# A change to a kernel

A Trainium2 kernel in Tile. Each change is traced through the code before it is run; then its result is given, and at the end why.

## The inputs

From the reference program:

~~~python
kernel_name = 'mk_conv_seq_d4_conv_nchw192_4d2840'
~~~

The reference program's inputs, by name, type and shape:

~~~text
x: float32 [4, 192, 64, 64]
L0_conv_gamma1: float32 [192]
L0_conv_beta1: float32 [192]
L0_conv_gamma2: float32 [192]
L0_conv_beta2: float32 [192]
L0_conv_temperature: float32 [6, 1, 1]
L0_conv_w_qkv: float32 [576, 192]
L0_conv_w_proj: float32 [192, 192]
L0_conv_w_p: float32 [18, 192, 3, 3]
L0_conv_b_p: float32 [18]
L0_conv_w_d: float32 [192, 192, 3, 3]
L0_conv_w_fc1: float32 [192, 768]
L0_conv_b_fc1: float32 [768]
L0_conv_w_fc2: float32 [768, 192]
L0_conv_b_fc2: float32 [192]
L1_conv_g_w: float32 [96, 192]
L1_conv_g_b: float32 [96]
L1_conv_theta_w: float32 [96, 192]
L1_conv_theta_b: float32 [96]
L1_conv_phi_w: float32 [96, 192]
L1_conv_phi_b: float32 [96]
L1_conv_W_w: float32 [192, 96]
L1_conv_W_b: float32 [192]
L2_conv_n1g: float32 [192]
L2_conv_n1b: float32 [192]
L2_conv_qkv_w: float32 [576, 192]
L2_conv_qkv_b: float32 [576]
L2_conv_temp: float32 [6, 1, 1]
L2_conv_rpb: float32 [225, 6]
L2_conv_proj_w: float32 [192, 192]
L2_conv_proj_b: float32 [192]
L2_conv_hft_w: float32 [192, 1, 3, 3]
L2_conv_hft_b: float32 [192]
L2_conv_n2g: float32 [192]
L2_conv_n2b: float32 [192]
L2_conv_fc1_w: float32 [768, 192]
L2_conv_fc1_b: float32 [768]
L2_conv_sgn_g: float32 [384]
L2_conv_sgn_b: float32 [384]
L2_conv_sg_w: float32 [384, 1, 3, 3]
L2_conv_sg_b: float32 [384]
L2_conv_fc2_w: float32 [192, 384]
L2_conv_fc2_b: float32 [192]
L3_conv_w1: float32 [48, 192]
L3_conv_gamma: float32 [48]
L3_conv_beta: float32 [48]
L3_conv_running_mean: float32 [48]
L3_conv_running_var: float32 [48]
L3_conv_w2: float32 [1728, 48]
L3_conv_b2: float32 [1728]
L3_conv_bias: float32 [192]
~~~

## The kernel

This version passes the check below. Parts that the changes do not touch are left out, as marked.

~~~python
from contextlib import ExitStack
import numpy as np
import concourse.bass as bass
import concourse.tile as tile
from concourse import mybir
from concourse.masks import make_identity
from concourse._compat import with_exitstack
F32 = mybir.dt.float32
I32 = mybir.dt.int32
AF = mybir.ActivationFunctionType
ALU = mybir.AluOpType
AX = mybir.AxisListType
PSUM = bass.MemoryType.PSUM
DRAM = bass.MemoryType.DRAM
B, C, H, W = 4, 192, 64, 64
HW = H * W
P = 96
NCH = 8
CN = HW // NCH
HEADS = 6
NEG = -1.0e30
WP = 66
NT = 33
XNW = WP * WP + 4
MID = WP + 1
TROWS = 35 * 128
RING = 11
GATHER_STEPS = NT * 9 + 12
TAPS = [(0, 1), (2, 3), (4, 5), (6, 7), (8,)]
QN, G, EXTRA = 256, 4, 2
NQ, NG = HW // QN, HW // 128 // G
WS, STRIDE, PAD = 8, 6, 3
NWIN = 11
SW = STRIDE * NWIN + 2
WG = 4
# ... lines 36 to 48 left out
def conv_seq_kernel(ctx: ExitStack, tc: tile.TileContext, a, out: bass.AP):
    nc = tc.nc
    big = ctx.enter_context(tc.tile_pool(name="big", bufs=2))
    wpool = ctx.enter_context(tc.tile_pool(name="weights", bufs=1))
    stats = ctx.enter_context(tc.tile_pool(name="stats", bufs=2))
    dram = ctx.enter_context(tc.tile_pool(name="tables", bufs=1, space=DRAM))
# ... lines 55 to 62 left out
    V = {}
    at = 0
    for name, n in _V96:
        V[name] = v96[:, at : at + 2 * n].rearrange("p (k n) -> p k n", k=2)
        at += 2 * n
    for name in _V96_ONE:
        V[name] = v96[:, at : at + 1]
# ... lines 70 to 72 left out
    at = 0
    for name, m, n in _V128:
        V[name] = v128[:, at : at + m * n].rearrange("p (m n) -> p m n", m=m)
# ... lines 76 to 91 left out
    bias = const([128, 3, 2, WS * WS], "bias")
    N1 = 2 * WS - 1
    with tc.tile_pool(name="rpb", bufs=1) as rp:
# ... lines 95 to 107 left out
    ident = const([128, 128], "ident")
# ... lines 109 to 111 left out
    mean384 = const([128, 128], "mean384")
# ... lines 113 to 132 left out
    for c in range(0, 32, HEADS):
        n = min(HEADS, 32 - c)
        nc.sync.dma_start(out=sel6[P : P + HEADS, c : c + n], in_=ident[0:HEADS, 0:n])
    def folded(name, gamma, beta, bias_):
        n = a[name].shape[1]
        to = dram.tile([P, 2, n], F32, tag=f"scaled_{name}", name=f"scaled_{name}")
        b2 = const([128, n // 128], f"bias_{name}")
        with tc.tile_pool(name="fold", bufs=1) as fp, tc.tile_pool(name="foldps", bufs=1, space=PSUM) as pp:
            w = fp.tile([P, 2, n], F32, tag="w", name=f"w_{name}")
            nc.sync.dma_start(out=w, in_=a[name].rearrange("(k p) n -> p k n", p=P))
            p = pp.tile([128, n // 128], F32, tag="p", name=f"p_{name}")
# ... lines 144 to 148 left out
            nc.vector.tensor_tensor(b2, p, bias_.rearrange("p m n -> p (m n)"), ALU.add)
            for k in range(2):
                nc.vector.tensor_scalar_mul(w[:, k, :], w[:, k, :], gamma[:, k])
            nc.sync.dma_start(out=to, in_=w)
        return to, b2
    fc1_dram, fc1_bias = folded("fc1", V["l0_g2"], V["l0_b2"], V["l0_bfc1"])
    fc1b_dram, fc1b_bias = folded("fc1T", V["l2_n2g"], V["l2_n2b"], V["l2_fc1b"])
    with tc.tile_pool(name="foldq", bufs=1, space=PSUM) as pp:
        p = pp.tile([128, 2, 512], F32, tag="p", name="p_qkv")
        n = 3 * C // 2
        for u in range(2):
            for k in range(2):
                nc.tensor.matmul(
                    p[P : P + 1, u, 0:n], lhsT=V["l2_n1b"][:, k], rhs=qkvT[:P, k, bass.ts(u, n)], start=k == 0, stop=k == 1
                )
        row = qkvT[P : P + 1, 1, :].rearrange("p (u n) -> p u n", u=2)
        nc.vector.tensor_tensor(row, row, p[P : P + 1, :, 0:n], ALU.add)
        for k in range(2):
            nc.vector.tensor_scalar_mul(qkvT[:P, k, :], qkvT[:P, k, :], V["l2_n1g"][:, k])
    def diagonals(name, w, m, taps, pool):
        p = w.shape[0]
        t = pool.tile([p, m, len(taps), p], F32, tag=f"diag_{name}", name=f"diag_{name}")
        for k in range(m):
            for j, tap in enumerate(taps):
                nc.gpsimd.tensor_scalar_mul(t[:, k, j, :], ident[:p, :p], w[:, k, tap : tap + 1])
        return t
    outb = const([P, 2], "outb")
    with tc.tile_pool(name="outb", bufs=1, space=PSUM) as pp:
        p = pp.tile([P, 2], F32, tag="outb", name="pob")
        for h in range(2):
            nc.tensor.matmul(p[:, h : h + 1], lhsT=wW[:, bass.ts(h, P)], rhs=V["l1_gb"], start=True, stop=True)
        nc.vector.tensor_tensor(outb, p, V["l1_Wb"].rearrange("p k n -> p (k n)"), ALU.add)
    tables = []
    with tc.tile_pool(name="zero", bufs=1) as zp:
        zero = zp.tile([128, 4 * C], F32, tag="zero", name="zero")
        nc.gpsimd.memset(zero, 0.0)
        for i in range(2):
            t = dram.tile([TROWS, 4 * C], F32, tag=f"table{i}", name=f"table{i}")
            first, last = 2 * WP + 2, WP + 1 + NT * 128
            nc.sync.dma_start(out=t[0:128], in_=zero)
            nc.sync.dma_start(out=t[128:first], in_=zero[: first - 128])
            nc.sync.dma_start(out=t[last : last + 128], in_=zero)
            nc.sync.dma_start(out=t[last + 128 : TROWS], in_=zero[: TROWS - last - 128])
            tables.append(t)
    xn_drams = [dram.tile([P, 2, XNW], F32, tag=f"xnd{i}", name=f"xnd{i}") for i in range(2)]
    x_drams = [dram.tile([P, 2, HW], F32, tag=f"xd{i}", name=f"xd{i}") for i in range(2)]
    def variances(pv, sq, mean):
        m, n = sq.shape[1:]
        for k in range(m):
            for j in range(4):
                nc.tensor.matmul(
                    pv[32 * j : 32 * j + 32, :], lhsT=mean[:, 0:32], rhs=sq[:, k, bass.ts(j, n // 4)],
                    start=k == 0, stop=k == m - 1,
                )
# ... lines 203 to 207 left out
    MEAN, DIFFERENCE, SQUARE, VARIANCE, INVERSE = range(5)
    def layer_norm_steps(src, n, dst, sb, ps, name, affine=None, rows=None, tag="v", bufs=2, own=""):
        pm = ps.tile([128, 512], F32, tag="n", name=f"pm_{name}")[:P, :n]
        for k in range(2):
            nc.tensor.matmul(pm, lhsT=mean192, rhs=src[:, k, :], start=k == 0, stop=k == 1)
        yield MEAN
        d = sb.tile([P, 2, 512], F32, tag=f"ln_d{own}", name=f"d_{name}", bufs=bufs)[:, :, :n]
        dst = d if dst is None else dst
        nc.vector.tensor_tensor(d, src, pm.unsqueeze(1).to_broadcast([P, 2, n]), ALU.subtract)
        yield DIFFERENCE
        sq = sb.tile([P, 2, 512], F32, tag=f"ln_sq{own}", name=f"sq_{name}")[:, :, :n]
        nc.scalar.activation(sq, d, AF.Square)
        yield SQUARE
        pv = ps.tile([128, 512], F32, tag=tag, name=f"pv_{name}", bufs=1)[:, 0 : n // 4]
        variances(pv, sq, mean192)
        r = sb.tile([128, 128], F32, tag="ln_r", name=f"r_{name}", bufs=2)[:, 0 : n // 4]
        nc.scalar.activation(r, pv, AF.Sqrt, bias=eps)
        yield VARIANCE
        nc.vector.reciprocal(r, r)
        yield INVERSE
        pb = spread_quarters(r, n, P, ps, name)
        for k in range(2):
            of, to, r = d[:, k, :], dst[:, k] if rows else dst[:, k, :], pb
            if rows:
                of, r = (t.rearrange("p (r c) -> p r c", r=rows) for t in (of, r))
            if affine is None:
                nc.vector.tensor_tensor(to, of, r, ALU.mult)
            else:
                nc.vector.tensor_tensor(of, of, r, ALU.mult)
                nc.scalar.activation(to, of, AF.Identity, bias=affine[1][:, k], scale=affine[0][:, k])
        return dst
# ... lines 239 to 245 stand in the diff
    def layer_norm(*args, **kw):
# ... lines 247 to 253 stand in the diff
        idx = pool.tile([128, NT, 9], I32, name=f"idx_{b}", tag="idx")
        xn = big.tile([P, 2, XNW], F32, tag="x", name=f"xn_{b}")
        xnv = xn[:, :, 0 : WP * WP].rearrange("p k (r c) -> p k r c", r=WP)
        for k in range(2):
            nc.gpsimd.memset(xn[:, k, 0:MID], 0.0)
            nc.gpsimd.memset(xn[:, k, 65 * WP : XNW], 0.0)
            nc.gpsimd.memset(
                xn[:, k, 2 * WP - 1 : 65 * WP - 1].rearrange("p (r c) -> p r c", c=WP)[:, :, 0:2], 0.0
            )
            nc.gpsimd.memset(xnv[:, k, 64, 65:66], 0.0)
        with ExitStack() as s:
            sb = s.enter_context(tc.tile_pool(name="l0a", bufs=2))
            s1 = s.enter_context(tc.tile_pool(name="l0a1", bufs=1))
            ps = s.enter_context(tc.tile_pool(name="l0aps", bufs=2, space=PSUM))
            for i in range(NCH):
                xi = sb.tile([P, 2, CN], F32, tag="xi", name=f"xi_{b}_{i}")
                nc.sync.dma_start(out=xi, in_=given(b)[:, :, bass.ts(i, CN)])
                layer_norm(
# ... lines 272 to 279 stand in the diff
                nc.sync.dma_start(out=wp[:, k, :, 0:18], in_=a["wp"][P * k : P * k + P])
            bp = s1.tile([128, 1], F32, tag="bp", name=f"bp_{b}")
            nc.gpsimd.memset(bp, 0.0)
            for q in range(4):
                nc.sync.dma_start(out=bp[32 * q : 32 * q + 18, :], in_=a["bp"])
# ... lines 285 to 328 stand in the diff
            nc.vector.tensor_copy(fi, pos)
            nc.vector.tensor_copy(fl, fi)
            nc.vector.tensor_tensor(fr, fl, pos, ALU.is_gt)
            nc.vector.tensor_tensor(fl, fl, fr, ALU.subtract)
            nc.vector.tensor_tensor(fr, pos, fl, ALU.subtract)
            nc.vector.tensor_scalar(pos, fr, -1.0, 1.0, ALU.mult, ALU.add)
            nc.vector.scalar_tensor_tensor(
                fl[:, :, 0:9], fl[:, :, 0:9], float(WP), fl[:, :, 9:18], ALU.mult, ALU.add
            )
            nc.vector.tensor_scalar(idx, fl[:, :, 0:9], float(MID), None, ALU.add)
        return pos, fr, idx
    def gather(b, s, at, m2):
        table = tables[b % len(tables)]
        pos, fr, idx = at
        keep = s.enter_context(tc.tile_pool(name="l0k", bufs=1))
        wkT, wvT, wv, wprojT = (halves(n, keep) for n in ("wkT", "wvT", "wv", "wprojT"))
        def long(name):
            n = a[name].shape[1]
            lo, hi = (keep.tile([128, n], F32, tag=f"{name}_{i}", name=f"{name}_{i}_{b}") for i in range(2))
            nc.sync.dma_start(out=lo, in_=a[name][64:C])
            nc.sync.dma_start(out=hi[64:128], in_=a[name][0:64])
            return lo, hi
        wk_long, wv_long = long("wkT"), long("wvT")
# ... lines 352 to 356 left out
        sb = s.enter_context(tc.tile_pool(name="l0b", bufs=3))
        ps = s.enter_context(tc.tile_pool(name="l0bps", bufs=1, space=PSUM))
# ... lines 359 to 361 left out
        for taps in TAPS:
            acc = [ps.tile([128, 512], F32, tag=f"h{h}", name=f"h{h}_{b}_{taps[0]}") for h in range(2)]
            for t in range(NT):
                e = t * 128 + MID
                xo = sb.tile([128, 2, C], F32, tag="xo", name=f"xo_{b}_{t}_{taps[0]}")
                if len(taps) == 2:
                    tt = sb.tile([128, C], F32, tag="tt", name=f"ti_{b}_{t}_{taps[0]}")
                else:
                    tt = xo[:, 1, :]
                nc.sync.dma_start(out=tt, in_=table[e : e + 128, 3 * C : 4 * C])
                for j, tap in enumerate(taps):
                    gt = ring[:, count % RING]
                    count += 1
                    nc.gpsimd.indirect_dma_start(
                        out=gt.rearrange("p r q c -> p (r q c)"), out_offset=None, in_=table[:, :],
                        in_offset=bass.IndirectOffsetOnAxis(ap=idx[:, t, tap : tap + 1], axis=0),
                    )
                    row = sb.tile([128, 2, C], F32, tag="row", name=f"row_{b}_{t}_{tap}")
                    nc.scalar.activation(row, gt[:, :, 0, :], AF.Copy, scale=pos[:, t, 9 + tap : 10 + tap])
                    nc.vector.scalar_tensor_tensor(
                        row, gt[:, :, 1, :], fr[:, t, 9 + tap : 10 + tap], row, ALU.mult, ALU.add
                    )
                    nc.scalar.activation(xo[:, j, :], row[:, 0, :], AF.Copy, scale=pos[:, t, tap : tap + 1])
                    nc.vector.scalar_tensor_tensor(
                        xo[:, j, :], row[:, 1, :], fr[:, t, tap : tap + 1], xo[:, j, :], ALU.mult, ALU.add
                    )
                    if j + 1 < len(taps):
                        yield
                for m in range(3):
                    nc.tensor.matmul(
                        acc[m // 2][:, bass.ts(m % 2, C)], lhsT=xo.rearrange("p j c -> p (j c)")[:, bass.ts(m, 128)],
                        rhs=tt, start=t == 0 and m % 2 == 0, stop=t == NT - 1, skip_group_check=True,
                    )
                yield
            m = 3 * (taps[0] // 2)
            nc.scalar.copy(hs[:, m : m + 2, :], acc[0][:, 0 : 2 * C].rearrange("p (j c) -> p j c", c=C))
            nc.scalar.copy(hs[:, m + 2, :], acc[1][:, 0:C])
        att = keep.tile([P, 2, P], F32, name=f"att_{b}", tag="att")
        sb = s.enter_context(tc.tile_pool(name="l0c", bufs=1))
        pg = ps.tile([128, 512], F32, tag="h0", name=f"pg_{b}")[:P, 0 : 2 * C].rearrange("p (k o) -> p k o", k=2)
        for c in range(2):
            for m in range(14):
                rows = slice(0, 128 if m < 13 else 64)
                nc.tensor.matmul(
                    pg[:, c, :], lhsT=hs[rows, m, bass.ts(c, P)], rhs=wd[rows, m, :], start=m == 0 and c == 0,
                    stop=m == 13, skip_group_check=True,
                )
            yield
        ts = sb.tile([P, 2, C], F32, tag="ts", name=f"ts_{b}")
        nc.vector.tensor_copy(ts, pg)
        yield
# ... lines 413 to 419 left out
        sq = hs[:P, 0:4, :].rearrange("p (k m) c -> p k m c", k=2)
        for c in range(2):
            pu = ps.tile([128, 512], F32, tag=f"h{c}", name=f"pu_{b}_{c}")[:P, 0 : 2 * C].rearrange("p (m c) -> p m c", m=2)
            for m, (w, split) in enumerate(((wkT, wk_long), (wvT, wv_long))):
# ... lines 424 to 426 left out
                nc.vector.tensor_tensor(sq[:, c, m, :], pu[:, m, :], w[:, c, :], ALU.mult)
            yield
        pn = ps.tile([128, 512], F32, tag="h0", name=f"pn_{b}")[:P, 0:C]
        pv = ps.tile([128, 512], F32, tag="h1", name=f"pv_{b}")[:P, 0:2]
        for c in range(2):
            nc.tensor.matmul(pn, lhsT=ones[:P, :P], rhs=sq[:, c, 0, :], start=c == 0, stop=c == 1)
        for h in range(2):
            for c in range(2):
                nc.tensor.matmul(
                    pv[:, h : h + 1], lhsT=sq[:, c, 1, bass.ts(h, P)], rhs=ones[:P, 0:1], start=c == 0, stop=c == 1
# ... lines 437 to 439 left out
        yield
        for r, p in ((rv, pv), (rk, pn)):
# ... lines 442 to 474 left out
    def mlp0(b, m2, pool, sb, ps):
        fc1, fc2 = halves_of("fc1", fc1_dram, pool), thick("fc2", 6, pool)
        xs, xns, norms = {}, {}, {}
# ... lines 478 to 480 left out
        def load_normalized(i):
            xn = xns[i] = pool.tile([P, 2, 8, WP], F32, tag="xn", name=f"xb_{b}_{i}")
            r = (1 + 8 * i) * WP
            nc.sync.dma_start(out=xn.rearrange("p k r c -> p k (r c)"), in_=xn_drams[b % 2][:, :, r : r + 8 * WP])
        def attend(i):
            x, xn = xs[i], xns.pop(i)
# ... lines 487 to 497 left out
        def norm(i, upto=None):
# ... lines 499 to 555 left out
    def layer1(b, kv, beside):
        ph, gx = kv
        with ExitStack() as s:
            keep = s.enter_context(tc.tile_pool(name="l1", bufs=1))
            sb = s.enter_context(tc.tile_pool(name="l1a", bufs=2))
            ps = s.enter_context(tc.tile_pool(name="l1ps", bufs=2, space=PSUM))
            ps1 = s.enter_context(tc.tile_pool(name="l1ps1", bufs=1, space=PSUM))
            step = 0
            if beside is not None:
                beside = beside(s)
# ... lines 566 to 584 left out
            def score(i, g):
# ... lines 586 to 588 left out
                to = slot(i, g)
# ... lines 590 to 595 left out
            def negated_max(i):
# ... lines 597 to 599 left out
                pt = ps1.tile([128, 2, 128], F32, tag="a", name=f"mt_{b}_{i}")
# ... lines 601 to 659 left out
    def windows(b, oi, load_image):
        inside = slice(PAD, PAD + W)
        with ExitStack() as s:
            sb = s.enter_context(tc.tile_pool(name="l2a", bufs=2))
            s1 = s.enter_context(tc.tile_pool(name="l2a1", bufs=1))
            ps = s.enter_context(tc.tile_pool(name="l2aps", bufs=1, space=PSUM))
            ps2 = s.enter_context(tc.tile_pool(name="l2aps2", bufs=2, space=PSUM))
# ... lines 667 to 679 left out
            given, norms, xws, qws = {}, {}, {}, {}
# ... lines 681 to 684 left out
            def load(wr):
                r0, r1, at = new_rows(wr)
# ... lines 687 to 696 left out
            def shared(wr, i):
                to, of = sets[wr % 2][i], sets[1 - wr % 2][i]
# ... lines 699 to 733 left out
            def scores(wr, g):
                qw, ks = qws[wr], sets[wr % 2][2]
                p = ps.tile([128, 3, 512], F32, tag="s", name=f"s_{b}_{wr}_{g}")
                for w in range(WG):
                    of = min(WG * g + w, NWIN - 1)
                    for h in range(2):
                        for e in range(3):
                            rows = slice(32 * e, 32 * e + 32)
                            at = 128 * (w // 2) + 64 * h
# ... lines 743 to 758 left out
            def exponentials(wr, g, ex):
                nc.scalar.activation(ex, ex, AF.Exp)
                ex = ex.rearrange("p (e u) j -> p e u j", e=3)
                sums = sb.tile([128, WG // 2, HEADS], F32, tag="sums", name=f"es_{b}_{wr}_{g}")
# ... lines 763 to 768 left out
            def turned(wr, g, pair, given):
# ... lines 770 to 772 left out
                pv = ps2.tile([128, 512], F32, tag="a", name=f"v_{b}_{wr}_{g}_{pair}")
# ... lines 774 to 782 left out
                pt = ps2.tile([128, 512], F32, tag="a", name=f"t_{b}_{wr}_{g}_{pair}")
# ... lines 784 to 788 left out
            def outputs(wr, pair, wins, v, et, sums):
                if wins[0] == 0:
                    pos[wr] = ps.tile([128, 2, WS, W], F32, tag="o", name=f"o_{b}_{wr}")
                for i, w in enumerate(wins):
                    c0 = STRIDE * w - PAD
                    d0, d1 = max(0, -c0), min(WS, W - c0)
                    first, last = w == 0, w == NWIN - 1
                    to = pos[wr][:, :, :, c0 + d0 : c0 + d1]
# ... lines 797 to 804 left out
                    nc.tensor.matmul(
                        to[P : P + HEADS, 0], lhsT=sums[:, pair, :], rhs=pixels, start=first, stop=last,
                        skip_group_check=True,
                    )
            def collect(wr):
                top = STRIDE * wr - PAD
                po = pos.pop(wr)
                ot = ots[wr] = sb.tile([P + HEADS, 2, WS, W], F32, tag="ot", name=f"ot_{b}_{wr}")
                nc.scalar.copy(ot[:, 0], po[0 : P + HEADS, 0])
                nc.scalar.copy(ot[:P, 1], po[:P, 1])
                if wr > 0:
                    prev = ots.pop(wr - 1)
                    for of in ((slice(0, P + HEADS), 0), (slice(0, P), 1)):
                        to = ot[of + (slice(0, WS - STRIDE),)]
                        nc.gpsimd.tensor_add(to, to, prev[of + (slice(STRIDE, WS),)])
            def ended(wr):
                top = STRIDE * wr - PAD
                last = top + STRIDE if wr < NWIN - 1 else H
                d0, d1 = max(0, -top), last - top
                return d0, d1, (d1 - d0) * W, (top + d0) * W
            def inverses(wr):
                d0, d1, n, _ = ended(wr)
                q = n // 4
                of = ots[wr][P : P + HEADS, 0, d0:d1, :].rearrange("p r c -> p (r c)")
# ... lines 829 to 835 left out
            def finish(wr, h):
                d0, d1, n, at = ended(wr)
# ... lines 838 to 845 left out
            pos, ots, inv = {}, {}, {}
# ... lines 847 to 902 left out
    def strips(held):
        tiles = {}
        def get(i):
            if i not in tiles:
                t = tiles[i] = held[:, i % held.shape[1]]
                nc.gpsimd.memset(t[:, :, :, 0:1], 0.0)
                nc.gpsimd.memset(t[:, :, :, W + 1 : W + 2], 0.0)
                if i == 0:
                    nc.gpsimd.memset(t[:, :, 0, 1 : W + 1], 0.0)
                if i == NCH - 1:
                    nc.gpsimd.memset(t[:, :, 9, 1 : W + 1], 0.0)
            return tiles[i]
        def share(i):
            if i > 0:
                nc.gpsimd.tensor_copy(get(i - 1)[:, :, 9, 1 : W + 1], get(i)[:, :, 1, 1 : W + 1])
                nc.gpsimd.tensor_copy(get(i)[:, :, 0, 1 : W + 1], get(i - 1)[:, :, 8, 1 : W + 1])
        return get, share
    def depthwise(strip, w, k, diag, taps, acc, ps, name):
        parts = strip.shape[0]
        def src(tap):
            return strip[:, k, tap // 3 : tap // 3 + 8, tap % 3 : tap % 3 + W]
        to = acc.rearrange("p (r c) -> p r c", c=W)
        last = None
        if taps:
            p = ps.tile([128, CN], F32, tag="t", name=name)[:parts]
            for j, tap in enumerate(taps):
                nc.tensor.matmul(p, lhsT=diag[:, k, j, :], rhs=src(tap), start=j == 0, stop=j == len(taps) - 1)
            last = p.rearrange("p (r c) -> p r c", c=W)
        for tap in range(9):
            if tap in taps:
                continue
            if last is None:
                nc.vector.tensor_scalar_mul(to, src(tap), w[:, k, tap : tap + 1])
            else:
                nc.vector.scalar_tensor_tensor(to, src(tap), w[:, k, tap : tap + 1], last, ALU.mult, ALU.add)
            last = to
    def project(b, x, oi, ps, taps):
        with ExitStack() as s:
            sb = s.enter_context(tc.tile_pool(name="l2b", bufs=2))
            s1 = s.enter_context(tc.tile_pool(name="l2b1", bufs=1))
            projT = halves("projT", s1)
            hft_diag = diagonals("hft", V["l2_hftw"], 2, taps, s1) if taps else None
            get, share = strips(s1.tile([P, 3, 2, 10, W + 2], F32, tag="hft", name=f"hft_{b}"))
            prs = {}
            def first(i):
                pr = sb.tile([P, 2, CN], F32, tag="pr", name=f"pr_{b}_{i}", bufs=3)
                prs[i] = pr
                for h in range(2):
                    p = ps.tile([128, CN], F32, tag="h", name=f"pp_{b}_{i}_{h}")[:P]
                    for k in range(2):
                        nc.tensor.matmul(
                            p, lhsT=projT[:, k, bass.ts(h, P)], rhs=oi[:, k, bass.ts(i, CN)], start=k == 0, stop=k == 1
                        )
                    nc.scalar.activation(pr[:, h, :], p, AF.Identity, bias=V["l2_projb"][:, h])
                sums = [pr.rearrange("p k n -> p (k n)").rearrange("p (r c) -> p r c", c=W)]
                for lev in range(3):
                    src = sums[-1]
                    nr, ncol = src.shape[1], src.shape[2]
                    pairs = src.rearrange("p (r e) c -> p e r c", e=2)
                    t = sb.tile([P, nr // 2, ncol], F32, tag=f"pt{lev}", name=f"pt_{b}_{i}_{lev}")
                    nc.vector.tensor_tensor(t, pairs[:, 0], pairs[:, 1], ALU.add)
                    pairs = t.rearrange("p r (c e) -> p e r c", e=2)
                    q = sb.tile([P, nr // 2, ncol // 2], F32, tag=f"pq{lev}", name=f"pq_{b}_{i}_{lev}")
                    nc.vector.tensor_tensor(q, pairs[:, 0], pairs[:, 1], ALU.add)
                    sums.append(q)
                for lev in range(1, 4):
                    nc.vector.tensor_scalar_mul(sums[lev], sums[lev], 0.25**lev)
                for lev in (2, 1):
                    fine = sums[lev].rearrange("p (r e) (c f) -> p e r c f", e=2, f=2)
                    coarse = sums[lev + 1]
                    for e in range(2):
                        nc.vector.tensor_tensor(
                            fine[:, e], fine[:, e], coarse.unsqueeze(3).to_broadcast(list(coarse.shape) + [2]), ALU.add
                        )
                t = get(i)
                for k in range(2):
                    nc.scalar.activation(
                        t[:, k, 1:9, 1 : W + 1], pr[:, k, :].rearrange("p (r c) -> p r c", c=W), AF.Copy, scale=3.0
                    )
                    for e in range(2):
                        to = t[:, k, 1 + e : 9 : 2, 1 : W + 1].rearrange("p r (c f) -> p r c f", f=2)
                        mean = sums[1][:, 4 * k : 4 * k + 4, :]
                        nc.vector.tensor_tensor(to, to, mean.unsqueeze(3).to_broadcast([P, 4, 32, 2]), ALU.subtract)
                share(i)
            def second(i):
                acc = sb.tile([P, 2, CN], F32, tag="acc", name=f"ha_{b}_{i}")
                for k in range(2):
                    depthwise(get(i), V["l2_hftw"], k, hft_diag, taps, acc[:, k, :], ps, f"ht_{b}_{i}_{k}")
                    nc.scalar.activation(acc[:, k, :], acc[:, k, :], AF.Sigmoid, bias=V["l2_hftb"][:, k])
                cols = bass.ts(i, CN)
                nc.vector.tensor_tensor(acc, acc, prs.pop(i), ALU.mult)
                nc.vector.tensor_tensor(x[:, :, cols], x[:, :, cols], acc, ALU.add)
            for i in range(NCH):
                first(i)
                yield 0.5
                if i > 0:
                    second(i - 1)
                    yield 1.0
            second(NCH - 1)
            yield 1.0
    def mlp(b, x, sums, sb, ps, taps):
        with ExitStack() as s:
            s1 = s.enter_context(tc.tile_pool(name="l2c1", bufs=1))
            fc1b, fc2b = halves_of("fc1T", fc1b_dram, s1), thick("fc2T", 3, s1)
# ... lines 1007 to 1013 stand in the diff
                if ms[0] == 3:
                    z1s[i] = s1.tile([128, 3, CN], F32, tag="z1", name=f"z1_{b}_{i}", bufs=3)
                    z2s[i] = s1.tile([128, 3, CN], F32, tag="z2", name=f"z2_{b}_{i}", bufs=2)
                for m in ms:
                    p = ps.tile([128, CN], F32, tag="h", name=f"h2_{b}_{i}_{m}")
                    for k in range(2):
                        nc.tensor.matmul(
                            p, lhsT=fc1b[:, k, bass.ts(m, 128)], rhs=hns[i][:, k, :], start=k == 0, stop=k == 1
                        )
                    nc.scalar.activation(
                        (z1s if m < 3 else z2s)[i][:, m % 3, :], p, AF.Gelu, bias=fc1b_bias[:, m : m + 1]
                    )
            def gate_mean(i):
                p = ps.tile([128, CN], F32, tag="n", name=f"zm_{b}_{i}")
                for m in range(3):
                    nc.tensor.matmul(p, lhsT=mean384, rhs=z2s[i][:, m, :], start=m == 0, stop=m == 2)
# ... lines 1030 to 1040 stand in the diff
                z2 = z2s.pop(i)
                pb = spread_quarters(r.pop(i), CN, 128, ps, f"z_{b}_{i}")
                nc.vector.tensor_tensor(z2, z2, pb.unsqueeze(1).to_broadcast([128, 3, CN]), ALU.mult)
                t = get(i)
                for m in range(3):
                    nc.scalar.activation(
                        t[:, m, 1:9, 1 : W + 1], z2[:, m, :].rearrange("p (r c) -> p r c", c=W), AF.Identity,
                        bias=V["l2_sgnb"][:, m], scale=V["l2_sgng"][:, m],
                    )
                share(i)
            def taps_of(i, m):
                acc = s1.tile([128, CN], F32, tag="acc", name=f"ga_{b}_{i}_{m}", bufs=2)
                depthwise(get(i), V["l2_sgw"], m, gate_diag, taps, acc, ps, f"gt_{b}_{i}_{m}")
                z1 = z1s[i][:, m, :]
                nc.vector.scalar_tensor_tensor(z1, acc, V["l2_sgb"][:, m], z1, ALU.add, ALU.mult)
            def narrow(i):
                z1 = z1s.pop(i)
                for h in range(2):
                    p = ps.tile([128, CN], F32, tag="h", name=f"f2_{b}_{i}_{h}")[:P]
                    for m in range(3):
                        nc.tensor.matmul(p, lhsT=fc2b[:, m, bass.ts(h, P)], rhs=z1[:, m, :], start=m == 0, stop=m == 2)
                    ends.append((i, h, p))
            def end():
                while ends:
                    i, h, p = ends.pop(0)
                    to = x[:, h, bass.ts(i, CN)]
                    nc.vector.scalar_tensor_tensor(
                        to, p, V["l2_fc2b"][:, h], to, ALU.add, ALU.add, accum_out=sums[:, h, i : i + 1]
                    )
            begin(0)
            hns[0] = links(norms.pop(0))
            with tc.manual_schedule():
                for i in range(NCH + 2):
                    gating, norming, last = i < NCH, i + 1 < NCH, i - 2
                    if last >= 0:
                        taps_of(last, 0)
                    end()
                    if gating:
                        widen(i, (3, 4, 5))
                    if norming:
                        begin(i + 1)
                        links(norms[i + 1], MEAN)
# ... lines 1083 to 1115 stand in the diff
            w1T = halves("w1T", s1)
            w2T = s1.tile([48, 4, C], F32, tag="w2T", name=f"w2T_{b}")
            nc.sync.dma_start(out=w2T, in_=a["w2T"][:, 0:4, :])
            mean = s1.tile([P, 2], F32, name=f"mean_{b}", tag="mean")
            nc.vector.tensor_reduce(mean, sums, AX.X, ALU.add)
            nc.vector.tensor_scalar_mul(mean, mean, 1.0 / HW)
            p = ps.tile([128, CN], F32, tag="h", name=f"pt_{b}")[:48, 0:1]
            for k in range(2):
                nc.tensor.matmul(p, lhsT=w1T[:, k, :], rhs=mean[:, k : k + 1], start=k == 0, stop=k == 1)
            gamma, beta, rmean, rvar = (v48[:, i : i + 1] for i in range(4))
            t = s1.tile([48, 2], F32, name=f"t_{b}", tag="t")
            nc.scalar.activation(t[:, 1:2], rvar, AF.Sqrt, bias=eps[:48])
            nc.vector.reciprocal(t[:, 1:2], t[:, 1:2])
            nc.vector.tensor_tensor(t[:, 0:1], p, rmean, ALU.subtract)
            nc.vector.tensor_scalar(t[:, 0:1], t[:, 0:1], gamma, t[:, 1:2], ALU.mult, ALU.mult)
            nc.vector.tensor_scalar(t[:, 0:1], t[:, 0:1], beta, 0.0, ALU.add, ALU.max)
            pw = ps.tile([128, CN], F32, tag="h", name=f"pw3_{b}")[:P, 0:8].rearrange("p (h t) -> p h t", h=2)
            for h in range(2):
                for tap in range(4):
                    nc.tensor.matmul(
                        pw[:, h, tap : tap + 1], lhsT=w2T[:, tap, bass.ts(h, P)], rhs=t[:, 0:1], start=True, stop=True
                    )
            w = s1.tile([P, 2, 4], F32, name=f"w3_{b}", tag="w")
# ... lines 1139 to 1156 stand in the diff
                        (2, ov[:, k, a0:, 0 : W - 1], up[:, :, 1:W]),
# ... lines 1158 to 1164 stand in the diff
            sb = s.enter_context(tc.tile_pool(name="norms", bufs=1))
            ps = s.enter_context(tc.tile_pool(name="restps", bufs=2, space=PSUM))
            wide = s.enter_context(tc.tile_pool(name="restps2", bufs=3 if alone else 5, space=PSUM))
            psums = Psums({"n": ps, "v": ps, "t": ps, "h": wide})
            other = iter(())
            if not alone:
                other = mlp0(b + 1, m2, s.enter_context(tc.tile_pool(name="l0d", bufs=1)), sb, psums)
            credit = 0.0
# ... lines 1173 to 1179 stand in the diff
                    next(other, None)
                    credit -= 1.0
            for _ in other:
                pass
    def weave(b, at, m2):
        def begin(s):
            parts = gather(b, s, at, m2)
            done = 0
            def go(step):
                nonlocal done
                upto = GATHER_STEPS + 1 if step is None else GATHER_STEPS * step // (NQ * NG)
                while done < upto:
                    done += 1
                    next(parts, None)
            return go
        return begin
    class Psums:
        def __init__(self, pools):
# ... lines 1198 to 1211 stand in the diff
        wide = s.enter_context(tc.tile_pool(name="l0dps2", bufs=5, space=PSUM))
        for _ in mlp0(0, m2, pool, sb, Psums({"n": ps, "v": ps, "h": wide})):
            pass
    for b in range(B):
        with ExitStack() as s:
            sb = s.enter_context(tc.tile_pool(name="l1x", bufs=1))
            ph = sb.tile([P, HW], F32, name=f"ph_{b}", tag="ph")
            gx = sb.tile([128, HW // 128, P + 1], F32, name=f"gx_{b}", tag="gx")
            beside, m2 = None, None
            if b + 1 < B:
                m2 = stats.tile([P, 2, C], F32, tag="m2", name=f"m2_{b + 1}")
            with ExitStack() as s2:
                making = keys(
                    b, ph, gx, s2.enter_context(tc.tile_pool(name="l1k", bufs=2)),
# ... lines 1226 to 1232 stand in the diff
                beside = weave(b + 1, at, m2)
            layer1(b, (ph, gx), beside)
        begun.close()
        sums = stats.tile([P, 2, NCH], F32, tag="sums", name=f"sums_{b}")
        x = big.tile([P, 2, HW], F32, tag="x", name=f"x_{b}")
        def load_image():
            for q in range(NCH):
                nc.sync.dma_start(out=x[:, :, bass.ts(q, CN)], in_=x_drams[b % 2][:, :, bass.ts(q, CN)])
        oi = big.tile([P, 2, HW], F32, tag="x", name=f"oi_{b}")
        windows(b, oi, load_image)
        held = [oi]
        del oi
        rest(b, x, held, sums, m2)
        del x
def _halves(v):
    v = v.reshape(2, P, -1)
    return np.concatenate([v[0], v[1]], axis=1)
def _arrays(i):
    T = lambda v: np.ascontiguousarray(v.T)
    vec = {
        "l0_g1": i["L0_conv_gamma1"], "l0_b1": i["L0_conv_beta1"], "l0_g2": i["L0_conv_gamma2"],
        "l0_b2": i["L0_conv_beta2"], "l0_bfc2": i["L0_conv_b_fc2"],
        "l0_temp": np.repeat(i["L0_conv_temperature"].reshape(HEADS), 32),
        "l1_Wb": i["L1_conv_W_b"], "l1_gb": i["L1_conv_g_b"], "l1_thetab": i["L1_conv_theta_b"],
# ... lines 1257 to 1261 left out
        "l3_bias": i["L3_conv_bias"], "l3_b2": i["L3_conv_b2"].reshape(C, 9),
# ... lines 1263 to 1267 left out
    p = np.arange(NT * 128).reshape(NT, 128).T
    tap = np.arange(9)
    p0 = np.concatenate(
        [(p // WP + 1)[:, :, None] + tap // 3 - 1, (p % WP + 1)[:, :, None] + tap % 3 - 1], axis=2
    ).astype(np.float32)
    qkv = i["L0_conv_w_qkv"]
    return {
# ... lines 1275 to 1277 left out
        "p0": p0,
        "wp": i["L0_conv_w_p"].reshape(18, C, 9).transpose(1, 2, 0),
        "bp": i["L0_conv_b_p"].reshape(18, 1),
        "wd": i["L0_conv_w_d"].reshape(C, C, 9).transpose(1, 2, 0),
        "wkT": T(qkv[C : 2 * C]), "wvT": T(qkv[2 * C :]), "wv": qkv[2 * C :],
        "wprojT": T(i["L0_conv_w_proj"]), "fc1": i["L0_conv_w_fc1"], "fc2": i["L0_conv_w_fc2"],
        "thetaT": T(i["L1_conv_theta_w"]), "phiT": T(i["L1_conv_phi_w"]), "gT": T(i["L1_conv_g_w"]),
        "wW": T(i["L1_conv_W_w"]),
        "qkvT": T(i["L2_conv_qkv_w"]), "qkvb": i["L2_conv_qkv_b"].reshape(1, 3 * C),
        "projT": T(i["L2_conv_proj_w"]), "fc1T": T(i["L2_conv_fc1_w"]), "fc2T": T(i["L2_conv_fc2_w"]),
        "rpb": T(i["L2_conv_rpb"][::-1]),
        "w1T": T(i["L3_conv_w1"]), "w2T": i["L3_conv_w2"].reshape(C, 9, 48).transpose(2, 1, 0),
# ... lines 1290 to 1293 left out
def kernel(**inputs):
    import concourse.bacc as bacc
    from concourse.bass_utils import run_bass_kernel_spmd
# ... lines 1297 to 1303 left out
    out = nc.dram_tensor("out_0_dram", (B, C, H, W), F32, kind="ExternalOutput").ap()
# ... lines 1305 to 1308 left out
~~~

## The check

Each version is built for the chip and then run in the instruction-level simulator with its race detector on. The run must end, and the outputs must be finite and agree with the reference within bounds. A version can fail by a data race, a semaphore race, a deadlock, NaN or inf, wrong values, a read of memory that it has not written, or a refusal by the build. The simulator fills memory that was never written with NaN and refuses most reads of bytes that still belong to an earlier tile. Tile gives a tile its slot at its first write; tiles of one tag take their slots in the order in which the code first writes them, while other ready work may be reordered; a deadlock over slots is found when the kernel is built. The race detector takes semaphore waits and drains, with what follows from them, as order. Queue order serves between TensorE's matmuls and transposes, except in the row-tile case below; on another engine it does not order a compute instruction's write after an earlier compute instruction's read, whatever the distance. It also counts as data races, when nothing orders them, two engines on one PSUM bank and 32-partition quadrant, reads included; two matmuls from different row tiles of one tiling mode into one bank and quadrant; and two Pool instructions in which different Q7 cores both read or both write the same 16 partitions, the cores being counted from each operand's start partition. A wait on an engine's compute instruction covers its earlier compute instructions. Most reads of SBUF or PSUM bytes last written under another tensor's name are refused, padding included.

## Change 1, to the kernel above

~~~diff
--- before.py
+++ after.py
@@ -239,7 +239,8 @@
     def links(steps, upto=None):
         while True:
             try:
-                if next(steps) == upto:
+                link = next(steps)
+                if upto is not None and link == upto:
                     return None
             except StopIteration as end:
                 return end.value
@@ -247,7 +248,7 @@
         return links(layer_norm_steps(*args, **kw))
     def given(b):
         return a["x"][b].rearrange("(k p) h w -> p k (h w)", p=P)
-    def offsets(b, pool, beside=None):
+    def offsets(b, pool, table_last=False):
         table = tables[b % len(tables)]
         pos = pool.tile([128, NT, 18], F32, name=f"pos_{b}", tag="pos")
         fr = pool.tile([128, NT, 18], F32, name=f"fr_{b}", tag="fr")
@@ -272,8 +273,7 @@
                     xi, CN, xnv[:, :, 1 + 8 * i : 9 + 8 * i, 1:65], sb, ps, f"l0_{b}_{i}",
                     affine=(V["l0_g1"], V["l0_b1"]), rows=8,
                 )
-                if beside is not None:
-                    beside()
+                yield
             wp = s1.tile([P, 2, 9, 32], F32, tag="wp", name=f"wp_{b}")
             nc.gpsimd.memset(wp, 0.0)
             for k in range(2):
@@ -285,44 +285,50 @@
             p0 = s1.tile([128, NT, 18], F32, tag="p0", name=f"p0_{b}")
             nc.sync.dma_start(out=p0, in_=a["p0"])
             G, T = 11, 3
-            for g in range(NT // G):
-                tt = sb.tile([128, G, C], F32, tag="tt", name=f"tt_{b}_{g}")
-                for j in range(G):
-                    t0 = (g * G + j) * 128 + MID
-                    pt = ps.tile([128, C], F32, tag="tr", name=f"pt_{b}_{g}_{j}")
-                    for k in range(2):
-                        nc.tensor.transpose(pt[:, bass.ts(k, P)], xn[:, k, t0 : t0 + 128], ident[:P, :P])
-                    nc.scalar.copy(tt[:, j, :], pt)
-                for q in range(4):
-                    e = g * G * 128 + (2 - q // 2) * WP + 2 - q % 2
-                    nc.sync.dma_start(
-                        out=table[e : e + G * 128, bass.ts(q, C)].rearrange("(j p) c -> p j c", p=128), in_=tt
-                    )
-            nc.sync.dma_start(out=xn_drams[b % 2], in_=xn)
-            for g0 in range(0, NT // T, 4):
-                ng = min(4, NT // T - g0)
-                m = 32 * ng
-                po = ps.tile([128, T * 128], F32, tag="off", name=f"po_{b}_{g0}", bufs=1)
-                for tap in range(9):
-                    for k in range(2):
-                        for q in range(ng):
-                            o = (g0 + q) * T * 128 + (tap // 3) * WP + tap % 3
-                            nc.tensor.matmul(
-                                po[32 * q : 32 * q + 32], lhsT=wp[:, k, tap, :], rhs=xn[:, k, o : o + T * 128],
-                                start=tap == 0 and k == 0, stop=tap == 8 and k == 1,
-                            )
-                ot = sb.tile([128, T * 128], F32, tag="ot", name=f"ot_{b}_{g0}")
-                nc.scalar.activation(ot[:m], po[:m], AF.Identity, bias=bp[:m])
-                pp = ps.tile([128, T, 4, 32], F32, tag="tr", name=f"pp_{b}_{g0}")
-                for j in range(T):
-                    nc.tensor.transpose(
-                        pp[:, j, 0:ng, :].rearrange("p q o -> p (q o)"), ot[:m, bass.ts(j, 128)], ident[:m, :m]
-                    )
-                tiles = slice(g0 * T, (g0 + ng) * T)
-                nc.vector.tensor_tensor(
-                    pos[:, tiles, :].rearrange("p (q j) o -> p j q o", j=T), pp[:, :, 0:ng, 0:18],
-                    p0[:, tiles, :].rearrange("p (q j) o -> p j q o", j=T), ALU.add,
-                )
+            def write_table():
+                for g in range(NT // G):
+                    tt = sb.tile([128, G, C], F32, tag="tt", name=f"tt_{b}_{g}")
+                    for j in range(G):
+                        t0 = (g * G + j) * 128 + MID
+                        pt = ps.tile([128, C], F32, tag="tr", name=f"pt_{b}_{g}_{j}")
+                        for k in range(2):
+                            nc.tensor.transpose(pt[:, bass.ts(k, P)], xn[:, k, t0 : t0 + 128], ident[:P, :P])
+                        nc.scalar.copy(tt[:, j, :], pt)
+                    for q in range(4):
+                        e = g * G * 128 + (2 - q // 2) * WP + 2 - q % 2
+                        nc.sync.dma_start(
+                            out=table[e : e + G * 128, bass.ts(q, C)].rearrange("(j p) c -> p j c", p=128), in_=tt
+                        )
+                    yield
+                nc.sync.dma_start(out=xn_drams[b % 2], in_=xn)
+            def convolve():
+                for g0 in range(0, NT // T, 4):
+                    ng = min(4, NT // T - g0)
+                    m = 32 * ng
+                    po = ps.tile([128, T * 128], F32, tag="off", name=f"po_{b}_{g0}", bufs=1)
+                    for tap in range(9):
+                        for k in range(2):
+                            for q in range(ng):
+                                o = (g0 + q) * T * 128 + (tap // 3) * WP + tap % 3
+                                nc.tensor.matmul(
+                                    po[32 * q : 32 * q + 32], lhsT=wp[:, k, tap, :], rhs=xn[:, k, o : o + T * 128],
+                                    start=tap == 0 and k == 0, stop=tap == 8 and k == 1,
+                                )
+                    ot = sb.tile([128, T * 128], F32, tag="ot", name=f"ot_{b}_{g0}")
+                    nc.scalar.activation(ot[:m], po[:m], AF.Identity, bias=bp[:m])
+                    pp = ps.tile([128, T, 4, 32], F32, tag="tr", name=f"pp_{b}_{g0}")
+                    for j in range(T):
+                        nc.tensor.transpose(
+                            pp[:, j, 0:ng, :].rearrange("p q o -> p (q o)"), ot[:m, bass.ts(j, 128)], ident[:m, :m]
+                        )
+                    tiles = slice(g0 * T, (g0 + ng) * T)
+                    nc.vector.tensor_tensor(
+                        pos[:, tiles, :].rearrange("p (q j) o -> p j q o", j=T), pp[:, :, 0:ng, 0:18],
+                        p0[:, tiles, :].rearrange("p (q j) o -> p j q o", j=T), ALU.add,
+                    )
+                    yield
+            for part in (convolve(), write_table()) if table_last else (write_table(), convolve()):
+                yield from part
             nc.vector.tensor_scalar(pos, pos, -1.0, 65.0, ALU.max, ALU.min)
             fi = s1.tile([128, NT, 18], I32, name=f"fi_{b}", tag="fi")
             fl = s1.tile([128, NT, 18], F32, name=f"fl_{b}", tag="fl")
@@ -1007,7 +1013,7 @@
             gate_diag = diagonals("gate", V["l2_sgw"], 3, taps, s1) if taps else None
             get, share = strips(big.tile([128, 4, 3, 10, W + 2], F32, tag="x", name=f"gate_{b}"))
             z1s, z2s, norms, hns, ends = {}, {}, {}, {}, []
-            r = {}
+            r, sqs = {}, {}
             def begin(i):
                 norms[i] = layer_norm_steps(x[:, :, bass.ts(i, CN)], CN, None, sb, ps, f"l2n2_{b}_{i}")
             def widen(i, ms):
@@ -1030,11 +1036,12 @@
                 return p
             def gate_difference(i, p):
                 nc.vector.tensor_tensor(z2s[i], z2s[i], p.unsqueeze(1).to_broadcast([128, 3, CN]), ALU.subtract)
+            def gate_square(i):
+                sq = sqs[i] = s1.tile([128, 3, CN], F32, tag="zsq", name=f"zsq_{b}_{i}")
+                nc.scalar.activation(sq, z2s[i], AF.Square)
             def gate_variance(i):
-                sq = s1.tile([128, 3, CN], F32, tag="zsq", name=f"zsq_{b}_{i}")
-                nc.scalar.activation(sq, z2s[i], AF.Square)
                 pv = ps.tile([128, 512], F32, tag="v", name=f"pvz_{b}_{i}", bufs=1)[:, 0:128]
-                variances(pv, sq, mean384)
+                variances(pv, sqs.pop(i), mean384)
                 r[i] = s1.tile([128, 128], F32, tag="zr", name=f"rz_{b}_{i}")
                 nc.scalar.activation(r[i], pv, AF.Sqrt, bias=eps)
             def gate_scale(i):
@@ -1083,33 +1090,34 @@
                     if gating:
                         p = gate_mean(i)
                     if norming:
-                        links(norms[i + 1], DIFFERENCE)
+                        links(norms[i + 1], SQUARE)
                     if gating:
                         gate_difference(i, p)
+                        gate_square(i)
                         widen(i, (0, 1, 2))
                     if last >= 0:
                         taps_of(last, 1)
-                    yield 1.0
                     if norming:
                         links(norms[i + 1], VARIANCE)
                     if gating:
                         gate_variance(i)
-                    if last >= 0:
-                        taps_of(last, 2)
-                    yield 1.0
                     if norming:
                         links(norms[i + 1], INVERSE)
                     if gating:
                         nc.vector.reciprocal(r[i], r[i])
+                    if last >= 0:
+                        taps_of(last, 2)
+                    yield 1.0 if gating else 1.5
                     if norming:
                         hns[i + 1] = links(norms.pop(i + 1))
                     if gating:
                         gate_scale(i)
                     hns.pop(i, None)
+                    yield 1.0 if last < 0 else 0.5 if gating else 1.5
                     if last >= 0:
                         narrow(last)
                 end()
-    def layer3(b, x, sums, ps):
+    def layer3(b, x, sums, ps, alone):
         with ExitStack() as s:
             sb = s.enter_context(tc.tile_pool(name="l3", bufs=2))
             s1 = s.enter_context(tc.tile_pool(name="l31", bufs=1))
@@ -1139,18 +1147,40 @@
             nc.vector.tensor_tensor(w, pw, V["l3_b2"][:, :, 0:4], ALU.add)
             xv = x.rearrange("p k (r c) -> p k r c", c=W)
             dst = out[b].rearrange("(k p) h w -> p k (h w)", p=P)
-            R = 16
+            diag = None
+            if alone:
+                diag = s1.tile([P, 2, 4, P], F32, tag="diag3", name=f"diag3_{b}")
+                for k in range(2):
+                    for tap in range(4):
+                        eng = nc.vector if tap % 2 else nc.gpsimd
+                        eng.tensor_scalar_mul(diag[:, k, tap, :], ident[:P, :P], w[:, k, tap : tap + 1])
+            R = 8
             for i in range(H // R):
-                o = sb.tile([P, 2, R * W], F32, tag="o", name=f"out_{b}_{i}")
+                o = sb.tile([P, 2, R * W], F32, tag="o", name=f"out_{b}_{i}", bufs=3)
                 ov = o.rearrange("p k (r c) -> p k r c", c=W)
                 a0 = 1 if i == 0 else 0
                 for k in range(2):
                     src = xv[:, k, R * i : R * i + R]
                     up = xv[:, k, R * i - 1 + a0 : R * i + R - 1]
-                    nc.vector.tensor_scalar(
-                        ov[:, k, :, 1:W], src[:, :, 0 : W - 1], w[:, k, 3:4], V["l3_bias"][:, k], ALU.mult, ALU.add
-                    )
-                    nc.vector.tensor_copy(ov[:, k, :, 0:1], V["l3_bias"][:, k].unsqueeze(1).to_broadcast([P, R, 1]))
+                    if alone and (2 * i + k) % 5 in (2, 4):
+                        p = ps.tile([128, CN], F32, tag="h", name=f"po3_{b}_{i}_{k}")[:P]
+                        pv = p.rearrange("p (r c) -> p r c", c=W)
+                        terms = [
+                            (1, pv, up),
+                            (0, pv[:, :, 1:W], up[:, :, 0 : W - 1]),
+                            (2, pv[:, :, 0 : W - 1], up[:, :, 1:W]),
+                            (3, pv[:, :, 1:W], src[:, :, 0 : W - 1]),
+                        ]
+                        for j, (tap, to, of) in enumerate(terms):
+                            nc.tensor.matmul(
+                                to, lhsT=diag[:, k, tap, :], rhs=of, start=j == 0, stop=j == 3, skip_group_check=True
+                            )
+                        nc.scalar.activation(o[:, k, :], p, AF.Identity, bias=V["l3_bias"][:, k])
+                        continue
+                    nc.scalar.activation(
+                        ov[:, k, :, 1:W], src[:, :, 0 : W - 1], AF.Identity, bias=V["l3_bias"][:, k], scale=w[:, k, 3:4]
+                    )
+                    nc.gpsimd.tensor_copy(ov[:, k, :, 0:1], V["l3_bias"][:, k].unsqueeze(1).to_broadcast([P, R, 1]))
                     for tap, to, of in (
                         (1, ov[:, k, a0:, :], up),
                         (0, ov[:, k, a0:, 1:W], up[:, :, 0 : W - 1]),
@@ -1158,7 +1188,7 @@
                     ):
                         nc.vector.scalar_tensor_tensor(to, of, w[:, k, tap : tap + 1], to, ALU.mult, ALU.add)
                 nc.sync.dma_start(out=dst[:, :, bass.ts(i, R * W)], in_=o)
-                yield 1.0
+                yield 0.5
     def rest(b, x, oi, sums, m2):
         with ExitStack() as s:
             alone = m2 is None
@@ -1173,7 +1203,7 @@
             def main():
                 yield from project(b, x, oi.pop(), psums, HFT_PE if alone else ())
                 yield from mlp(b, x, sums, sb, psums, GATE_PE if alone else ())
-                yield from layer3(b, x, sums, psums)
+                yield from layer3(b, x, sums, psums, alone)
             for part in main():
                 credit += part
                 while credit >= 1.0:
@@ -1198,14 +1228,19 @@
             self.pools = pools
         def tile(self, *args, tag, **kw):
             return self.pools[tag].tile(*args, tag=tag, **kw)
-    begun = ExitStack()
+    begun, at = ExitStack(), None
     second = begun.enter_context(tc.tile_pool(name="l0second", bufs=1))
     with ExitStack() as s:
         sb = s.enter_context(tc.tile_pool(name="l0first", bufs=1))
         m2 = stats.tile([P, 2, C], F32, tag="m2", name="m2_0")
-        for _ in gather(0, s, offsets(0, sb), m2):
-            pass
-        at = offsets(1, second)
+        parts = offsets(1, second, table_last=True)
+        for k, _ in enumerate(gather(0, s, links(offsets(0, sb)), m2)):
+            if k % 20 == 10 and k < 15 * 20:
+                try:
+                    next(parts)
+                except StopIteration as end:
+                    at = end.value
+        assert at is not None
     with ExitStack() as s:
         sb, pool = (s.enter_context(tc.tile_pool(name=n, bufs=1)) for n in ("norms0", "l0d0"))
         ps = s.enter_context(tc.tile_pool(name="l0dps", bufs=2, space=PSUM))
@@ -1226,7 +1261,11 @@
                     s2.enter_context(tc.tile_pool(name="l1kps", bufs=2, space=PSUM)),
                 )
                 if 0 < b < B - 1:
-                    at = offsets(b + 1, sb, lambda: next(making, None))
+                    parts = offsets(b + 1, sb)
+                    for _ in range(NCH):
+                        next(parts)
+                        next(making, None)
+                    at = links(parts)
                 for _ in making:
                     pass
             if b + 1 < B:
~~~

### Trace

1. The hunks in order.
 - `links`: the stop test gains `upto is not None`.
 - `offsets`: becomes a generator with `table_last`. It yields after each of 8 chunks, 3 table groups and 3 convolution groups. Pools `l0a`, `l0a1`, `l0aps`; buffers `xn`, `table`, `xn_drams`.
 - `mlp`: new `sqs`; `gate_square` split from `gate_variance` (tag `zsq`); norm links and yields moved.
 - `layer3`: takes `alone`; new `diag3`; R goes from 16 to 8; `o` has bufs=3; a PE path in PSUM tag `h`; left tap on ScalarE, column 0 on Pool; yield 0.5.
 - `rest`: passes `alone`.
 - Start: image 1's `offsets` runs inside image 0's `gather`.
 - Loop over b: 8 explicit `next(parts)`, then `links(parts)`.

2. `links`. `offsets` yields None. Would `links(offsets(0, sb))` stop at once? With `upto=None` the new test is false for every yield, so the generator runs to StopIteration and `end.value` is `(pos, fr, idx)`. With MEAN = 0, `upto is not None` holds and `link == 0` stops. The layer norm called with no `upto` still runs through to `dst`. All call forms in print are right.

3. Trip count at the start. `offsets(1)` yields 8 + 3 + 3 = 14 times (g0 = 0, 4, 8; g = 0, 1, 2), so the 15th `next` returns the tuple. The condition `k % 20 == 10 and k < 300` gives k = 10, 30, ..., 290: 15 calls. Does `gather` reach k = 290? Four tap pairs give 66 yields each, the single tap 33, in all 297. At k = 290 the loop is still in the last tap, so the assert holds.

4. Pool nesting. `gather` opens `l0k`, `l0b`, `l0bps` before its first yield; `l0a`, `l0a1`, `l0aps` open at k = 10 and close at k = 290. `l0c` opens only after the tap loop, past 297 yields. The lifetimes nest last-in, first-out.

5. PSUM there. `l0aps` has `n` x2, `v` x1, `tr` x2 (384 fp32 at most, one bank), `off` x1: 6 banks. The tap loop adds `h0` and `h1`: 8 of 8. `spread_quarters` is left out, but it also works from `Psums({"n","v","h"})`, which supplies only those tags; `n` fits. Full, with nothing printed that overflows.

6. SBUF there. `l0a` is xi 8192 + ln_d 8192 + ln_sq 8192 + ln_r 1024 + tt 16896 + ot 3072 = 45568 bytes; `l0a1` is about 9.5 KB. `big` is 2 x 34880, `l0b` 11520, the two offset sets 11880. The homes of `ring` (11 x 3072 = 33792 bytes), `hs` and `wd` are left out, as are many constants. A total cannot be formed. `ring` just fits a 34880-byte slot of `big`, which RING = 11 would explain, but no printed line settles it.

7. Slots of `big`. xn_1 is first written at k = 10. Can it wait for ever? xn_0's last readers are the transposes, the convolution and the DMA to `xn_drams`, all traced before `gather` begins, so its slot frees without help from `gather`. If `ring` holds the second slot it was first written before k = 10. No cycle.

8. DRAM. `gather(0)` reads `tables[0]`; `offsets(1)` writes `tables[1]` and `xn_drams[1]`. They are disjoint. Within `offsets(1)`, `convolve` and `write_table` both only read `xn`, so `table_last` changes no value. Both use tag `tr` in code order, each `pt` and `pp` evacuated before the next allocation needs its slot. `pos`, clamped afterwards, has all its tiles written: 12 + 12 + 9 = 33.

9. Middle b. Each `next(parts)` runs one chunk, then `next(making, None)`, as `beside` did. `links(parts)` does the remainder and returns the tuple.

10. `mlp`. Is `zsq` read before it is written? In trip i, `gate_difference`, `gate_square`, then `variances(pv, sqs.pop(i), mean384)`, all under `gating`. One slot suffices: the next square follows this variance. The norm's steps run MEAN, SQUARE, VARIANCE, INVERSE in order.

11. Manual order with `mlp0` resumed at yields: is a slot held across one that was free before? At the first yield r (`ln_r`, 2 slots) and d are held, as at the old second yield; `pv`, `ln_sq` and `pm` are already consumed. At the second yield only hns, strips and z tiles are held; `narrow` and its `h` banks come after, and `end()` follows before the next yield. Norming trips are gating trips, so the first yield is 1.0 as the old one. No new hold appears. Trip 0, trip 5 (`taps_of(3, ...)` before `gate_scale(5)`) and trip 9 keep strips i-2 in the ring of 4.

12. `layer3` PE path. (2i+k) % 5 in (2, 4): i = 0 gives 0 and 1, so the first strip never takes it and `up` has a full 8 rows wherever it does (i = 1, k = 0: rows 7 to 14). The first matmul covers all 512 columns of one bank with `start`; the Trainium skill's PSUM page says bits are then set there and later writes add. Taps 0, 2, 3 land on shifted 63-column views, matching the vector path. K = M = 96, operands in SBUF, output 2 KiB.

13. The other path. ScalarE fills columns 1 to 63, Pool column 0 from SBUF bias; together every byte of `ov` is written before VectorE adds. The GPSIMD page bars PSUM, and no Pool operand here is in PSUM. `o` falls from 2 x 8192 to 3 x 4096 bytes; `diag3` adds 3072, so the net falls by 1024. `diag3`'s eight blocks are disjoint and all written before the first matmul.

14. Weighing. No certain fault emerged. The riskiest access is image 1's `offsets` inside `gather(0)`: PSUM exactly full, SBUF not summable. The nesting is closed by `k % 20 == 10 and k < 15 * 20` and the slot by xn_0's earlier readers. The forecast is a pass, with a space refusal as the remaining risk.

Verdict before the run: it passes the check (chance of passing: 81 in 100).

### Result

The version passed the check.

## Why change 1 passed

A near version read memory that it had not written, or went out of bounds:

~~~text
RuntimeError: Attempt to read data for psum tensor po3_3_0_1_52092 (id: 3481) accessed memory that's potentially conflicting with
  - f2_3_7_1_52036 (line 1230, id: 3478)
~~~

From that version to this one:

~~~diff
--- before.py
+++ after.py
@@ -1163,11 +1163,11 @@
                     src = xv[:, k, R * i : R * i + R]
                     up = xv[:, k, R * i - 1 + a0 : R * i + R - 1]
-                    if alone and (2 * i + k) % 5 in (1, 3):
+                    if alone and (2 * i + k) % 5 in (2, 4):
                         p = ps.tile([128, CN], F32, tag="h", name=f"po3_{b}_{i}_{k}")[:P]
                         pv = p.rearrange("p (r c) -> p r c", c=W)
                         terms = [
-                            (1, pv[:, a0:], up),
-                            (0, pv[:, a0:, 1:W], up[:, :, 0 : W - 1]),
-                            (2, pv[:, a0:, 0 : W - 1], up[:, :, 1:W]),
+                            (1, pv, up),
+                            (0, pv[:, :, 1:W], up[:, :, 0 : W - 1]),
+                            (2, pv[:, :, 0 : W - 1], up[:, :, 1:W]),
                             (3, pv[:, :, 1:W], src[:, :, 0 : W - 1]),
                         ]
~~~

The place most easily broken is the new TensorE path in `layer3`. It accumulates four taps into one `h` tile. Between them its matmuls must write all 512 columns (the first, `(1, pv, up)` with `start=j == 0`, does so alone), because `nc.scalar.activation(o[:, k, :], p, ...)` then reads the whole tile.

For i = 0, `up` has only 7 rows (`a0` = 1), so row 0 would get nothing from it. The line that keeps this right is `if alone and (2 * i + k) % 5 in (2, 4):`. At i = 0 the values are 0 and 1, so the first strip stays on the elementwise path, and `pv` and `up` both have 8 rows.

The near version used `(1, 3)`, which takes i = 0, k = 1, with `pv[:, a0:]`. There taps 1, 0 and 2 miss row 0, and tap 3 writes only `1:W` of it. Column 0 of row 0 is therefore never written in `po3_3_0_1`. The activation reads it while it still holds bytes of `f2_3_7_1`, an earlier `h` tile from `narrow`. The message names exactly these two tiles. The rule comes from the check's statement and the message: most reads of bytes that still belong to an earlier tile are refused.

On a chip. No chip run of this version is shown, and a pass in the simulator leaves that open.

The trace in hindsight. The forecast was right. Step 12 decided it: it recounted the residues at i = 0 and showed that the first matmul covers the bank.

Step 11 holds too: in trip 5 all three calls, `taps_of(3, 0)`, `taps_of(3, 1)` and `taps_of(3, 2)`, come before `gate_scale(5)`.

Steps 5 and 6 rested on left-out lines (`spread_quarters`, the homes of `ring`, `hs`, `wd`), and step 7 partly on a guess about `ring`. The pass settles that the build finds room and no slot deadlock. Step 14 named image 1's `offsets` as riskiest, whereas the near version failed in `layer3`.

To carry over. When an elementwise sum with a shortened edge strip is moved to PSUM accumulation, check for the edge trip that the matmuls together write every element that the evacuation reads.
